# A change to a kernel

A Trainium2 kernel in Tile. Each change is traced through the code before it is run; then its result is given, and at the end why.

## The inputs

The reference program's inputs, by name, type and shape:

~~~text
L0_attn_x: float32 [1, 4096, 256]
L0_attn_Wq: float32 [256, 256]
L0_attn_bq: float32 [256]
L0_attn_Wk: float32 [256, 256]
L0_attn_bk: float32 [256]
L0_attn_Wv: float32 [256, 256]
L0_attn_bv: float32 [256]
L0_attn_Wo: float32 [256, 256]
L0_attn_bo: float32 [256]
L0_attn_dp_w1: float32 [256, 128]
L0_attn_dp_b1: float32 [128]
L0_attn_ln_g: float32 [128]
L0_attn_ln_b: float32 [128]
L0_attn_dp_w2: float32 [128, 1]
L0_attn_dp_b2: float32 [1]
L0_attn_g_w1: float32 [1, 16]
L0_attn_g_b1: float32 [16]
L0_attn_g_w2: float32 [16, 1]
L0_attn_g_b2: float32 [1]
L0_ffn_w_shared_in: float32 [256, 512]
L0_ffn_w_shared_out: float32 [256, 256]
L0_ffn_w1_shared: float32 [256, 512]
L0_ffn_w2: float32 [8, 256, 256]
L0_ffn_w_gate: float32 [256, 8]
L0_ffn_gate_bias: float32 [8]
L0_c: float32 [1, 256]
L0_wmod: float32 [256, 1536]
L1_attn_Wq: float32 [256, 256]
L1_attn_Wk: float32 [256, 256]
L1_attn_Wv: float32 [256, 256]
L1_attn_Wb: float32 [256, 4]
L1_attn_Wgamma: float32 [256, 4]
L1_attn_rot_logit: float32 [4]
L1_attn_conv_q: float32 [256, 4]
L1_attn_conv_k: float32 [256, 4]
L1_attn_conv_v: float32 [256, 4]
L1_attn_o_norm_w: float32 [64]
L1_attn_Wo: float32 [256, 256]
L1_attn_frac_conv_w: float32 [4, 256, 2]
L1_attn_frac_gate_w: float32 [256, 1]
L1_attn_frac_gate_b: float32 [1]
L1_attn_mixer_norm_w: float32 [256]
L1_ffn_weight_q: int8 [256, 256]
L1_ffn_weight_scale: float32 [256]
L1_ffn_bias: float32 [256]
L1_c: float32 [1, 256]
L1_wmod: float32 [256, 1536]
~~~

## The kernel

This version passes the check below. Parts that the changes do not touch are left out, as marked.

~~~python
from contextlib import ExitStack
import concourse.bass as bass
import concourse.tile as tile
from concourse import mybir
from concourse._compat import with_exitstack
F32 = mybir.dt.float32
F32R = mybir.dt.float32r
BF16 = mybir.dt.bfloat16
I8 = mybir.dt.int8
I32 = mybir.dt.int32
AF = mybir.ActivationFunctionType
ALU = mybir.AluOpType
AX = mybir.AxisListType
PSUM = bass.MemoryType.PSUM
P = 128
S = 4096
C = 256
NT = S // P
NB = S // 512
# ... lines 20 to 22 left out
AHEAD = 4
HIGH = -4096
# ... lines 25 to 29 left out
C_QK = 0
C_KQ = C_QK + P
C_N = C_KQ + P
# ... lines 33 to 45 stand in the diff
    a, b = i[:, None], i[None, :]
    chunk = (a // 32) == (b // 32)
    k = np.zeros((P, K_N), np.float32)
    k[:, K_ID : K_ID + P] = np.eye(P)
# ... lines 50 to 59 left out
    ang = np.arange(S, dtype=f)[:, None] * freq[None, :]
# ... lines 61 to 83 left out
class _Net:
    def __init__(self, ctx, tc, a, out):
        self.ctx, self.tc, self.nc, self.a, self.out = ctx, tc, tc.nc, a, out
        self.n = 0
    def t(self, pool, shape, tag, dt=F32, bufs=None):
        self.n += 1
        more = {} if bufs is None else {"bufs": bufs}
        return pool.tile(shape, dt, tag=tag, name=f"{tag}_{self.n}", **more)
# ... lines 92 to 95 left out
    def cols(self, pool, vec, n, tag):
# ... lines 97 to 107 left out
    def mm(self, out, lhsT, rhs, start=True, skip=False):
        self.tc.keep_in_program_order(
            self.nc.tensor.matmul(out, lhsT, rhs, start=start, stop=True, skip_group_check=skip)
        )
# ... lines 112 to 116 left out
        self.ident = self.k[:, K_ID : K_ID + P]
# ... lines 118 to 121 left out
    def modulations(self, wp, pp):
# ... lines 123 to 134 left out
        eye = self.ident.unsqueeze(1)
        self.mods = [{}, {}]
        def load(layer, two):
            cols = slice(512 * two, 512 * two + 512)
            src = self.a[f"L{layer}_wmod"].rearrange("(k p) n -> p k n", p=P)
            nc.sync.dma_start(out=wms[layer][:, :, cols], in_=src[:, :, cols])
        def made(layer, two):
# ... lines 142 to 145 left out
            for n, name in enumerate((("sa", "ca"), ("ga", "sb"), ("cb", "gb"))[two]):
                row = ps[:, C * n : C * n + C]
# ... lines 148 to 150 left out
                col = self.t(cp, [P, 2], f"{name}{layer}")
                own = self.o[:, 26, :].rearrange("p (k q) -> p k q", k=2)
# ... lines 153 to 161 left out
                if layer == 1 and name in ("sb", "cb"):
                    wide = self.t(cp, [P, C], f"{name}r")
# ... lines 164 to 176 left out
    def attention(self):
# ... lines 178 to 183 left out
        dp = self.ctx.enter_context(tc.tile_pool(name="halves", bufs=1, space=bass.MemoryType.DRAM))
# ... lines 185 to 187 left out
        for at in (C_QK, C_KQ):
# ... lines 189 to 196 left out
        with ExitStack() as c:
# ... lines 198 to 205 left out
            self.early = e(tc.tile_pool(name="early", bufs=2))
# ... lines 207 to 228 left out
        steps, need, first, order, ahead = self.steps, self.need, self.first, self.order, self.ahead
# ... lines 230 to 240 left out
        values, tail = None, None
        later, count = [], 0
# ... lines 243 to 271 left out
        cols = slice(0, S) if b is None else slice(512 * b, 512 * (b + 1))
# ... lines 273 to 280 left out
        cols = slice(512 * T, 512 * (T + 1))
# ... lines 282 to 289 left out
    def attn_inputs(self):
        nc, tc, a = self.nc, self.tc, self.a
        gate = self.t(self.ctx_attn, [P, NT], "gate")
        with tc.tile_pool(name="aw", bufs=1) as wp, tc.tile_pool(name="ain", bufs=2) as ip, tc.tile_pool(
# ... lines 294 to 365 left out
                def by_channel(k):
                    ps = self.t(pp, [P, 512], "ps")
                    for s in range(4):
                        self.tp(ps[:, s * P : (s + 1) * P], x4[:, s, k * P : (k + 1) * P], self.ident)
                    nc.scalar.activation(
                        hT[:, k, :], ps, AF.Identity, bias=m["sa"][:, k : k + 1], scale=m["ca"][:, k : k + 1]
                    )
# ... lines 373 to 393 left out
                def gates():
                    pg = self.t(pp, [P, 4], "ps")
                    for s in range(4):
                        self.mm(pg[:, s : s + 1], more["g16"][:, s * P : (s + 1) * P], gw2)
                    self.dv(nc.vector.tensor_copy(glog[:, 4 * b : 4 * b + 4], pg))
# ... lines 399 to 473 left out
    def values(self, n):
        return self.vall[:, n, 0 : 16 * 17].rearrange("p (h d) -> p h d", d=17)[:, :, 0:16]
    def maxima(self, g, T, k):
# ... lines 477 to 479 left out
        pieces = []
        def add(pair, tiles, reduced, masked=False):
# ... lines 482 to 531 left out
        def halves():
            nm = self.t(self.rowp, [P, 4, 4], "nm")
            self.dv(nc.vector.tensor_reduce(nm, mx[:, :, :, 0 : 2 + T], AX.X, ALU.max, negate=True))
            hi = pad[:, :, 0, :]
# ... lines 536 to 553 left out
    def weighted(self, g, T):
# ... lines 555 to 561 left out
        def times_values(n, es, half):
            parts, at = [], 0
# ... lines 564 to 566 left out
            if len(parts) == 1:
                j, lo, w, at = parts[0]
                parts = [(j, lo, w // 2, at), (j, lo + w // 2, w // 2, at + w // 2)]
            some = parts[: len(parts) // 2] if half == 0 else parts[len(parts) // 2 :]
            for i, (j, lo, w, at) in enumerate(some):
                for h in range(4):
                    head = 17 * (4 * g + h)
                    self.mm(
# ... lines 575 to 578 left out
                        skip=True,
# ... lines 580 to 585 left out
        def logits(n, es, pair):
# ... lines 587 to 592 left out
            for j, lo, w in units[n]:
                for par, ps in enumerate(pss):
                    rows = slice(64 * par, 64 * par + 50)
                    self.mm(
# ... lines 597 to 600 left out
                        skip=masked,
# ... lines 602 to 607 left out
        for n in range(len(units)):
            es = []
            yield (
                [lambda n=n, es=es, pair=pair: logits(n, es, pair) for pair in range(2)],
                lambda half, n=n, es=es: times_values(n, es, half),
# ... lines 613 to 615 left out
        ps = self.t(self.ps_m, [P, 2, 512], "m")
# ... lines 617 to 631 left out
    def mixture(self):
        nc, tc = self.nc, self.tc
        with ExitStack() as c:
            e = c.enter_context
            self.mw = e(tc.tile_pool(name="mw", bufs=1))
            self.ms = e(tc.tile_pool(name="ms", bufs=2))
            self.xp = e(tc.tile_pool(name="mx", bufs=3))
            self.pa = e(tc.tile_pool(name="mpa", bufs=4, space=PSUM))
            self.pb = e(tc.tile_pool(name="mpb", bufs=4, space=PSUM))
            self.xd = self.t(self.dram, [NB, P, 4, C], "xd")
            self.xs = {0: self.t(self.xp, [P, 4, C], "x")}
            self.load_x(1)
            self.w["2"] = [self.t(self.mw, [P, 2, 8, C], f"w2{k}", F32R) for k in range(2)]
            so = self.t(self.mw, [P, 2, C], "wso")
            nc.sync.dma_start(out=so, in_=self.w["so"])
            self.w["so"] = so
            for n, f in enumerate(self.before_experts(0)):
                f()
# ... lines 650 to 656 stand in the diff
                ahead = self.before_experts(b + 1) if b + 1 < NB else []
                slots = [0, 0, 1, 2, 3, 5, 7, 7, 9, 10, 10, 11, 12, 13, 14, 15, 16, 17]
                for n, f in enumerate(self.experts(b)):
# ... lines 660 to 744 stand in the diff
        self.dv(nc.vector.tensor_scalar(cut.bitcast(I32), full.bitcast(I32), HIGH, None, ALU.bitwise_and))
        nc.scalar.copy(high, cut)
        self.dv(nc.gpsimd.tensor_tensor(low, full, cut, ALU.subtract))
    def mixture_vectors(self):
        nc, a, cp = self.nc, self.a, self.const
        m = self.mods[0]
# ... lines 751 to 757 left out
        def kept(to, src, shape, op, by):
            t = self.t(self.early, [P, 512], "full")
            flat = t[:, 0 : shape[0] * shape[1]]
            wide = flat.rearrange("p (k n) -> p k n", k=shape[0])
            nc.sync.dma_start(out=wide, in_=src)
            nc.gpsimd.tensor_tensor(wide, wide, by.unsqueeze(1).to_broadcast([P, *shape]), op)
            nc.sync.dma_start(out=to, in_=wide)
# ... lines 765 to 767 left out
        xs = a["L0_attn_x"].rearrange("o (n p) c -> p (o n) c", p=P)
        for n in (0, 2):
            kept(x0[:, n : n + 2, :], xs[:, n : n + 2, :], (2, C), ALU.add, bo)
    def mixture_early(self):
# ... lines 772 to 776 left out
        pieces = []
# ... lines 778 to 782 left out
    def split(self, src, high, low):
        nc = self.nc
        full = self.t(self.early, [P, 512], "full")
        nc.sync.dma_start(out=full, in_=src)
        cut = self.t(self.early, [P, 512], "cut")
# ... lines 788 to 790 left out
    def split_expert(self, pool, k, e):
        nc, w = self.nc, self.w
        src = self.a["L0_ffn_w2"][e : e + 2, k * P : (k + 1) * P, :].rearrange("e p c -> p e c")
        full = self.t(pool, [P, 512], "full")
        nc.sync.dma_start(out=full.rearrange("p (e c) -> p e c", e=2), in_=src)
        gb2 = self.mods[0]["gb"].unsqueeze(1).to_broadcast([P, 2, C])
        wide = full.rearrange("p (e c) -> p e c", e=2)
        nc.vector.tensor_tensor(wide, wide, gb2, ALU.mult)
        cut = self.t(pool, [P, 512], "cut")
# ... lines 800 to 803 left out
    def before_experts(self, b):
        nc, sp, w, m = self.nc, self.ms, self.w, self.mods[0]
        x4 = self.xs[b]
        oT = self.t(sp, [P, 2, 512], "oT", bufs=1)
        hT = self.t(sp, [P, 2, 512], "hT", bufs=1)
# ... lines 809 to 818 left out
        xn = self.t(sp, [P, 4, C], "xn", bufs=1)
# ... lines 820 to 829 left out
        def projected(half):
# ... lines 831 to 835 left out
            two = slice(2 * half, 2 * half + 2)
# ... lines 837 to 852 left out
        def by_channel(k):
            ps = self.t(self.pa, [P, 512], "a")
            for s in range(4):
                self.tp(ps[:, s * P : (s + 1) * P], xn[:, s, k * P : (k + 1) * P], self.ident)
            nc.scalar.activation(
                hT[:, k, :], ps, AF.Identity, bias=m["sb"][:, k : k + 1], scale=m["cb"][:, k : k + 1]
            )
            self.halves(hT[:, k], hs[:, 0, k], hs[:, 1, k])
        def wide(t):
            return t.unsqueeze(2).to_broadcast([P, 4, 8])
        def gate():
            pg = self.t(self.pa, [P, 4, 8], "a")
# ... lines 865 to 904 left out
        def hidden(i, hc, second):
            sums[second] = ps = self.t(self.pa, [P, 512], "a")
            cols = slice(second * C + hc * P, second * C + (hc + 1) * P)
            products = [(k, wi, hi) for k in range(2) for wi, hi in ((0, 0), (0, 1), (1, 0))]
# ... lines 909 to 919 left out
        pieces = [
# ... lines 921 to 936 left out
    def experts(self, b):
# ... lines 938 to 940 left out
        pieces = []
# ... lines 942 to 946 left out
        def pair(x, rows, s, ep):
            ps = self.t(self.pb, [P, 2, C], "b")
            products = [(k, hi, wi) for k in range(2) for hi, wi in ((0, 0), (0, 1), (1, 0))]
# ... lines 950 to 962 left out
        for s in range(4):
            x, rows = self.xs[b][:, s, :], slice(s * P, (s + 1) * P)
            pieces.append(lambda x=x, rows=rows: shared(x, rows))
            for ep in range(4):
                pieces.append(lambda x=x, rows=rows, s=s, ep=ep: pair(x, rows, s, ep))
        return pieces
    def layer1(self):
        nc, tc, a = self.nc, self.tc, self.a
        with ExitStack() as c:
            e = c.enter_context
            self.wp = wp = e(tc.tile_pool(name="lw", bufs=1))
            self.sp = e(tc.tile_pool(name="ls", bufs=2))
            self.kept = e(tc.tile_pool(name="lk", bufs=KEPT))
            self.xp = e(tc.tile_pool(name="lx", bufs=4))
            self.dp = e(tc.tile_pool(name="ld", bufs=2, space=bass.MemoryType.DRAM))
# ... lines 978 to 987 stand in the diff
                nc.gpsimd.memset(u, 0.0)
# ... lines 989 to 999 stand in the diff
            ahead = 0.0
            for at in back:
                if at is not None:
                    alone(at)
                ahead += RATE
                while ahead >= 1.0:
                    next(front, None)
                    ahead -= 1.0
    def stream(self, parts):
        waiting = []
        def later(n, f, quiet=False):
            waiting.append([n, f, quiet])
        def due(step):
            for w in waiting:
                w[0] -= step
            while any(w[0] <= 0 for w in waiting):
                w = next(w for w in waiting if w[0] <= 0)
# ... lines 1017 to 1020 left out
        for at in parts(later):
            yield at
            yield from due(1)
        while waiting:
            yield from due(1)
    def layer1_weights(self):
        nc, a, wp = self.nc, self.a, self.wp
        m = self.mods[1]
# ... lines 1029 to 1031 left out
        w["bg"] = self.t(wp, [P, 2, 9], "bg")
        for src, lo, hi in (("Wb", 0, 4), ("Wgamma", 4, 8), ("frac_gate_w", 8, 9)):
            nc.sync.dma_start(
                out=w["bg"][:, :, lo:hi], in_=a["L1_attn_" + src].rearrange("(k p) n -> p k n", p=P)
            )
        w["bgb"] = self.t(wp, [P, 9], "bgb")
        nc.vector.memset(w["bgb"], 0.0)
# ... lines 1039 to 1054 stand in the diff
        w["unmix"] = self.t(wp, [P, 4], "unmix")
        nc.vector.tensor_scalar(w["unmix"], w["mix"], -1.0, 1.0, ALU.mult, ALU.add)
        w["o"] = self.weight(wp, a["L1_attn_Wo"], C, "Wo")
        onw = self.t(wp, [P, 1], "onw")
        for half in range(2):
            nc.sync.dma_start(
                out=onw[64 * half : 64 * half + 64, :],
# ... lines 1062 to 1068 left out
        words = self.t(self.sp, [P, 2, C // 4], "gs", I32)
# ... lines 1070 to 1073 left out
        for k in range(2):
            ps = self.t(self.pf, [P, C], "f", BF16)
# ... lines 1076 to 1079 left out
            nc.vector.tensor_copy(w["qT"][:, k, :], ps)
        w["wsg"] = self.rows(wp, a["L1_ffn_weight_scale"], C, "wsg")
        nc.vector.tensor_tensor(w["wsg"], w["wsg"], m["gb"], ALU.mult)
# ... lines 1083 to 1104 stand in the diff
    def norm_block(self, b):
        nc, sp = self.nc, self.sp
        x4 = self.xs[b]
        st = self.t(sp, [P, 4, 6], "nst")
        mv = self.t(sp, [P, 4, 2], "nmv")
        rs = self.t(sp, [P, 4], "nrs")
        nm = self.t(sp, [P, 4], "nnm")
        def statistics(ss):
            for s in ss:
                self.dv(nc.vector.bn_stats(st[:, s, :], x4[:, s, :]))
            for s in ss:
                self.dv(nc.vector.bn_aggr(mv[:, s, :], st[:, s, :]))
        def roots():
            ve = self.t(sp, [P, 4], "nve")
            self.dv(nc.vector.tensor_scalar(ve, mv[:, :, 1], LN_EPS, None, ALU.add))
            nc.gpsimd.tensor_tensor(rs, ve, self.mhalf[:, 0:4], ALU.pow)
        def apply():
            self.dv(nc.vector.scalar_tensor_tensor(nm, mv[:, :, 0], -1.0, rs, ALU.mult, ALU.mult))
            self.xn = xn = self.t(sp, [P, 4, C], "nxn", bufs=1)
            for s in range(4):
                nc.scalar.activation(
                    xn[:, s, :], x4[:, s, :], AF.Identity, bias=nm[:, s : s + 1], scale=rs[:, s : s + 1]
                )
        return [lambda: statistics((0, 1)), lambda: statistics((2, 3)), roots, apply]
    def tp(self, out, src, ident):
        self.tc.keep_in_program_order(self.nc.tensor.transpose(out, src, ident))
    def dv(self, ins):
        self.tc.keep_in_program_order(ins)
    def mma(self, out, lhsT, rhs, k, n):
# ... lines 1134 to 1158 stand in the diff
        )
# ... lines 1160 to 1166 stand in the diff
        yield None
        gc = self.t(sp, [P, 4, 4, 4], "gc", bufs=1)
        for s in range(4):
            nc.gpsimd.tensor_tensor(
                gc[:, s],
                bg[:, s, 4:8].unsqueeze(2).to_broadcast([P, 4, 4]),
                w["masks"][:, D_CH : D_CH + 4].unsqueeze(1).to_broadcast([P, 4, 4]),
                ALU.mult,
            )
        self.blocks[b] = blk = {"bg": bg, "trig": trig}
# ... lines 1177 to 1213 stand in the diff
            turn = blk["trig"][:, s, 32 * z : 32 * z + 32].unsqueeze(1).to_broadcast([P, 4, 32])
            nc.gpsimd.tensor_tensor(cs[:, z], turn, mix, ALU.mult)
        rot = self.t(sp, [P, 2, 4, 64], "rot")
        for h in range(4):
            nc.scalar.activation(rot[:, :, h, :], qk[:, :, h, :], AF.Identity, scale=w["unmix"][:, h : h + 1])
        by = [self.t(sp, [P, 8, 32, 2], f"by{z}", bufs=1) for z in range(2)]
        rot8 = rot.rearrange("p i h d -> p (i h) d")
        kept["rot"] = rot
        def turning():
            for z in range(2):
                self.dv(
                    nc.vector.tensor_tensor(
                        by[z].rearrange("p (i h) f two -> p i (h f) two", i=2),
                        qk.rearrange("p i h (f two) -> p i (h f) two", two=2),
                        cs[:, z]
                        .rearrange("p h f -> p (h f)")
                        .unsqueeze(1)
# ... lines 1231 to 1235 left out
        def turned():
            t = self.t(sp, [P, 8, 64], "turned", bufs=1)
            self.dv(
                nc.vector.tensor_tensor(t[:, :, 0:32], by[0][:, :, :, 0], by[1][:, :, :, 1], ALU.subtract)
            )
            self.dv(nc.vector.tensor_tensor(t[:, :, 32:64], by[1][:, :, :, 0], by[0][:, :, :, 1], ALU.add))
            self.dv(nc.vector.tensor_tensor(rot8, rot8, t, ALU.add))
            kept["sq"] = t
            nc.scalar.activation(t, rot8, AF.Square)
        def lengths():
            ss = self.t(sp, [P, 8], "ss")
            self.dv(nc.vector.tensor_reduce(ss, kept.pop("sq"), AX.X, ALU.add))
# ... lines 1248 to 1252 left out
            for h in range(4):
                nc.scalar.activation(kk[:, h, :], rot[:, 1, h, :], AF.Identity, scale=rk[:, h : h + 1])
        later(1, turning, quiet=True)
# ... lines 1256 to 1289 stand in the diff
        def mixed():
            self.dv(nc.vector.scalar_tensor_tensor(mixer, mixer, rg, w["gmw"], ALU.mult, ALU.mult))
            x = self.xs[b][:, s, :]
# ... lines 1293 to 1299 stand in the diff
        ps = self.t(self.pf, [P, 2, 2, P], "f")
        for src, out in ((kept["rot"][:, 0], ps[:, 0]), (kept["kk"], ps[:, 1])):
            for pair in range(2):
                self.tp(
                    out[:, pair, :],
                    src[:, 2 * pair : 2 * pair + 2, :].rearrange("p h d -> p (h d)"),
                    self.ident,
                )
        nc.scalar.copy(qT, ps[:, 0])
        nc.scalar.copy(kT, ps[:, 1])
        kept.update(qT=qT, kT=kT)
    def products(self, n, later):
        nc, sp, kept = self.nc, self.sp, self.tiles[n]
        b, t = divmod(n, 4)
        if t == 0:
            self.Ls = self.t(sp, [P, 32, 32], "Ls")
        beta = self.blocks[b]["bg"][:, t, 0:4]
        ps = [self.t(self.pf, [P, 2, P], "f") for _ in range(2)]
        for pair in range(2):
            for par in range(2):
                rows = slice(64 * par, 64 * par + 64)
                self.mm(ps[par][:, pair, :], kept["kT"][rows, pair, :], kept["kT"][rows, pair, :])
        L = self.t(sp, [P, 4, P], "L", bufs=1)
        for h in range(4):
            pair, par = divmod(h, 2)
            nc.scalar.activation(L[:, h, :], ps[par][:, pair, :], AF.Identity, scale=beta[:, h : h + 1])
        flat = self.t(self.dp, [32 * 513], "dL")
        dL = flat[0 : 32 * 512].rearrange("(i c h j) -> i c h j", c=4, h=4, j=32)
        diagonal = flat.rearrange("(i z) -> i z", z=513)[:, 0:512].rearrange("i (c h z) -> i c h z", c=4, h=4)
        for c in range(4):
            at = slice(32 * c, 32 * c + 32)
            nc.sync.dma_start(out=dL[:, c], in_=L[at, :, at])
        for c in range(4):
            nc.sync.dma_start(out=diagonal[:, c, :, 0:1], in_=beta[32 * c : 32 * c + 32, :].unsqueeze(2))
        for e in range(2):
            at = 64 * e + 16 * t
            nc.sync.dma_start(out=self.Ls[at : at + 16], in_=dL.rearrange("i c h j -> (c h) i j"))
        if t == 3:
            self.solve(b, later)
    def solve(self, b, later):
        nc, sp, Ls = self.nc, self.sp, self.Ls
        T = self.t(sp, [P, 16, 32], "T", bufs=1)
        nc.gpsimd.memset(T, 0.0)
        for e in range(2):
            half = slice(64 * e, 64 * e + 64)
# ... lines 1345 to 1348 left out
        def column(j):
# ... lines 1350 to 1360 left out
            self.dv(nc.vector.tensor_tensor(below, below, step[:, 0:m, 0:n], ALU.subtract))
        def last():
            column(30)
            dU = self.t(self.dp, [4, 4, 4, 32, 32], "dU")
# ... lines 1365 to 1369 left out
            for t in range(4):
                for c in range(4):
                    at = slice(32 * c, 32 * c + 32)
                    nc.sync.dma_start(
                        out=self.U[(4 * b + t) % 6][at, :, at], in_=dU[t, c].rearrange("h j r -> j h r")
                    )
# ... lines 1376 to 1382 stand in the diff
        self.columns = self.columns[n:]
    def backs(self, later):
        for n in range(NT):
            if n == 0:
                self.from_inverse(0)
                yield 0
            yield from self.scan(n, later)
            for at, f, quiet in (
# ... lines 1391 to 1405 left out
        nc, kept = self.nc, self.tiles[n]
        U = self.U[n % 6]
        ps = self.t(self.pf, [P, 4, P], "f")
# ... lines 1409 to 1418 left out
    def scan(self, n, later):
        nc, sp, kept = self.nc, self.sp, self.tiles[n]
        u, wT, gm = kept["u"], kept["w"], self.blocks[n // 4]["gm"][:, n % 4]
        kept["states"] = []
        kept["ut"] = ut = self.t(sp, [P, 4, 64], "ut")
        for c in range(4):
            rows = slice(32 * c, 32 * c + 32)
            state = self.state
            kept["states"].append(state)
            pw = self.t(self.pw, [P, 2, 512], "w")
            for pair in range(2):
                for par in range(2):
                    half = slice(64 * par, 64 * par + 64)
                    self.mm(pw[rows, par, 64 * pair : 64 * pair + 64], wT[half, pair, rows], state[half, pair, :])
            gs = self.t(sp, [P, 2, 64], "gs")
            for pair in range(2):
                nc.scalar.activation(
                    gs[:, pair, :], state[:, pair, :], AF.Identity, scale=gm[:, pair, c : c + 1]
                )
            self.solving(3)
            self.dv(
                nc.vector.tensor_tensor(
                    ut[rows].rearrange("p (a b) d -> p a b d", b=2),
                    u[rows].rearrange("p (a b) d -> p a b d", b=2),
                    pw[rows, :, 0:128].rearrange("p b (a d) -> p a b d", d=64),
                    ALU.subtract,
# ... lines 1445 to 1447 left out
            yield b if (c == 2 and n + 1 < NT) else None
            if c == 2 and n + 1 < NT:
                self.from_inverse(n + 1)
                yield None
            for pair in range(2):
                for par in range(2):
                    h = 2 * pair + par
                    self.mm(
                        pw[64 * par : 64 * par + 64, 0, 128 + 64 * pair : 192 + 64 * pair],
                        kept["kk"][rows, h, :],
                        ut[rows, h, :],
                    )
            self.state = self.t(sp, [P, 2, 64], "S", bufs=7)
            self.solving()
            self.dv(
                nc.vector.tensor_tensor(
                    self.state, gs, pw[:, 0, 128:256].rearrange("p (a d) -> p a d", d=64), ALU.add
                )
            )
            yield None
    def weights(self, n):
        nc, kept = self.nc, self.tiles[n]
        ps = [self.t(self.pf, [P, 2, P], "f") for _ in range(2)]
        for pair in range(2):
            for par in range(2):
                rows = slice(64 * par, 64 * par + 64)
                self.mm(ps[par][:, pair, :], kept["kT"][rows, pair, :], kept["qT"][rows, pair, :])
        self.solving()
        kept["A"] = A = self.t(self.sp, [P, 4, P], "A")
        mask = self.w["masks"][:, D_INC : D_INC + P].unsqueeze(1).to_broadcast([P, 2, P])
        for par, ps in enumerate(ps):
# ... lines 1479 to 1481 left out
    def outputs(self, n):
        nc, sp, kept = self.nc, self.sp, self.tiles[n]
        po = self.t(self.pw, [P, 2, 512], "o")
        for c in range(4):
            rows = slice(32 * c, 32 * c + 32)
            for pair in range(2):
                for par in range(2):
                    half = slice(64 * par, 64 * par + 64)
# ... lines 1490 to 1499 left out
        for h in range(4):
            pair, par = divmod(h, 2)
            self.mm(
# ... lines 1503 to 1506 left out
                skip=True,
# ... lines 1508 to 1512 left out
        nc, sp, kept = self.nc, self.sp, self.tiles[n]
# ... lines 1514 to 1522 left out
        self.dv(nc.vector.scalar_tensor_tensor(os_, os_, 1.0 / 64, kept["eps"], ALU.mult, ALU.add))
        kept["ro"] = self.power(sp, os_, 4, "ro")
    def normed_outputs(self, n):
        nc, kept = self.nc, self.tiles[n]
# ... lines 1527 to 1536 left out
        nc, kept = self.nc, self.tiles[n]
        ps = self.t(self.pf, [P, 2, P], "f")
# ... lines 1539 to 1544 left out
        kept = self.tiles[n]
# ... lines 1546 to 1549 left out
        nc, sp, kept = self.nc, self.sp, self.tiles[n]
# ... lines 1551 to 1560 left out
        nc, sp, kept, m = self.nc, self.sp, self.tiles[n], self.mods[1]
# ... lines 1562 to 1568 left out
        self.dv(nc.vector.tensor_reduce(am, y, AX.X, ALU.max, apply_absolute_value=True))
# ... lines 1570 to 1572 left out
        nc, sp, kept = self.nc, self.sp, self.tiles[n]
# ... lines 1574 to 1581 left out
        nc, kept = self.nc, self.tiles[n]
        ps = self.t(self.pf, [P, 2, P], "f", BF16)
# ... lines 1584 to 1588 left out
        kept = self.tiles[n]
# ... lines 1590 to 1593 left out
        nc, kept = self.nc, self.tiles.pop(n)
# ... lines 1595 to 1602 left out
def two_layers(ctx: ExitStack, tc: tile.TileContext, a: dict, out: bass.AP):
    net = _Net(ctx, tc, a, out)
    net.setup()
    net.dram = ctx.enter_context(tc.tile_pool(name="kept", bufs=1, space=bass.MemoryType.DRAM))
    net.right = ExitStack()
    net.o = net.t(net.right.enter_context(tc.tile_pool(name="heads", bufs=1, side="right")), [P, NT, C], "o")
    net.keys = net.right.enter_context(tc.tile_pool(name="keys", bufs=1, side="right"))
    with tc.tile_pool(name="attn", bufs=1) as ap_:
# ... lines 1611 to 1614 left out
_OUTS = [((1, S, C), "float32")]
# ... lines 1616 to 1630 left out
    shape, dtype = _OUTS[0]
# ... lines 1632 to 1636 left out
~~~

## The check

Each version is built for the chip and then run in the instruction-level simulator with its race detector on. The run must end, and the outputs must be finite and agree with the reference within bounds. A version can fail by a data race, a semaphore race, a deadlock, NaN or inf, wrong values, a read of memory that it has not written, or a refusal by the build. The simulator fills memory that was never written with NaN and refuses most reads of bytes that still belong to an earlier tile. Tile gives a tile its slot at its first write; tiles of one tag take their slots in the order in which the code first writes them, while other ready work may be reordered; a deadlock over slots is found when the kernel is built. The race detector takes semaphore waits and drains, with what follows from them, as order. Queue order serves between TensorE's matmuls and transposes, except in the row-tile case below; on another engine it does not order a compute instruction's write after an earlier compute instruction's read, whatever the distance. It also counts as data races, when nothing orders them, two engines on one PSUM bank and 32-partition quadrant, reads included; two matmuls from different row tiles of one tiling mode into one bank and quadrant; and two Pool instructions in which different Q7 cores both read or both write the same 16 partitions, the cores being counted from each operand's start partition. A wait on an engine's compute instruction covers its earlier compute instructions. Most reads of SBUF or PSUM bytes last written under another tensor's name are refused, padding included.

## Change 1, to the kernel above

~~~diff
--- before.py
+++ after.py
@@ -33,13 +33,10 @@
 D_INC = 0
 D_CH = D_INC + P
 D_N = D_CH + 4
-LEAD = 21
-RATE = 48 / 60
-KEPT = 9
-A_N = 4 * 2 * 2 * 512
-B_W = {3: 384, 2: 384, 1: 384, 0: 256}
-B_AT = {3: A_N, 2: A_N + 4 * 384, 1: A_N + 8 * 384, 0: A_N + 12 * 384}
-W_N = A_N + 12 * 384 + 4 * 256
+LEAD = 11
+RATE = 35 / 60
+KEPT = 8
+KINDS = ("m", "q", "k", "v")
 def _constants():
     import numpy as np
     i = np.arange(P)
@@ -650,7 +647,8 @@
                 if 9 <= n < 13:
                     for k in range(2):
                         self.split_expert(self.ms, k, 2 * (n - 9))
-            taps = self.taps_in_weights()
+            self.taps_by_row()
+            pieces = []
             for b in range(NB):
                 if b + 2 < NB:
                     self.load_x(b + 2)
@@ -660,85 +658,82 @@
                     f()
                     while ahead and slots[-len(ahead)] <= n:
                         ahead.pop(0)()
-                    if b and n in (1, 4, 8) and taps:
-                        taps.pop(0)()
+                    if n % 2 and pieces:
+                        pieces.pop(0)()
                 nc.sync.dma_start(out=self.xd[b], in_=self.xs.pop(b))
                 if b == NB - 2:
                     self.right.close()
-                    self.taps = self.t(
-                        self.ctx.enter_context(tc.tile_pool(name="taps", bufs=1, side="right")),
-                        [P, W_N],
-                        "taps",
-                        F32R,
-                    )
-                    for at in range(0, W_N, 1728):
-                        nc.sync.dma_start(
-                            out=self.taps[:, at : at + 1728].bitcast(F32), in_=self.td[:, at : at + 1728]
-                        )
+                    pieces = self.front_weights()
     def load_x(self, b):
         self.xs[b] = x4 = self.t(self.xp, [P, 4, C], "x")
         xs = self.a["L0_attn_x"].rearrange("o (n p) c -> p (o n) c", p=P)
         self.nc.sync.dma_start(out=x4, in_=xs[:, 4 * b : 4 * b + 4, :])
-    def taps_in_weights(self):
-        nc, a, dp = self.nc, self.a, self.dram
-        self.td = td = self.t(dp, [P, W_N], "td")
-        taps = self.t(self.mw, [P, 3 * C, 4], "taps")
-        wide = self.t(self.mw, [P, 2, 3 * C], "wqkv")
-        for i, name in enumerate("qkv"):
-            cols = slice(C * i, C * i + C)
+    def taps_by_row(self):
+        nc, a = self.nc, self.a
+        self.rows_of = {}
+        for name in "qkv":
+            self.rows_of[name] = t = self.t(self.mw, [P, C, 4], "taps" + name)
             nc.sync.dma_start(
-                out=taps[:, cols, :].rearrange("p c t -> p (c t)"),
+                out=t.rearrange("p c t -> p (c t)"),
                 in_=a["L1_attn_conv_" + name].rearrange("c t -> (c t)").partition_broadcast(P),
             )
+        self.rows_of["m"] = t = self.t(self.mw, [P, C, 2], "tapsm")
+        for i in range(4):
             nc.sync.dma_start(
-                out=wide[:, :, cols], in_=a["L1_attn_W" + name].rearrange("(k p) n -> p k n", p=P)
-            )
-        fw = self.t(self.mw, [P, 4, 2, 2], "fw")
+                out=t[32 * i : 32 * i + 32].rearrange("p c t -> p (c t)"),
+                in_=a["L1_attn_frac_conv_w"][i].rearrange("c t -> (c t)").partition_broadcast(32),
+            )
+        self.fw = fw = self.t(self.mw, [P, 4, 2, 2], "fw")
         nc.sync.dma_start(
             out=fw.rearrange("p i k t -> p (i k) t"),
             in_=a["L1_attn_frac_conv_w"].rearrange("i (k p) t -> p (i k) t", p=P),
         )
-        own = self.t(self.mw, [P, 2], "own")
-        self.dv(nc.vector.tensor_tensor(own, fw[:, 0, :, 1], fw[:, 1, :, 1], ALU.add))
-        for i in (2, 3):
-            self.dv(nc.vector.tensor_tensor(own, own, fw[:, i, :, 1], ALU.add))
-        self.dv(nc.vector.tensor_scalar(own, own, 2.0, None, ALU.add))
-        pieces = []
-        def kept(full, outs):
-            _, n, width = full.shape
-            cut = self.t(self.ms, [P, 512], "cut")[:, 0 : n * width].rearrange("p (n w) -> p n w", n=n)
+    def front_weights(self):
+        nc, tc, a = self.nc, self.tc, self.a
+        fp = self.fp = self.ctx.enter_context(tc.tile_pool(name="front", bufs=1, side="right"))
+        self.fx = self.ctx.enter_context(tc.tile_pool(name="shifts", bufs=4, side="right"))
+        self.wqkv = wqkv = self.t(fp, [P, 2, 2, 3 * C], "wqkv", F32R)
+        self.cw = cw = {kind: self.t(fp, [P, 8, 32], "cw" + kind) for kind in KINDS}
+        self.own = own = self.t(fp, [P, 2, P], "own")
+        self.rows_d = {}
+        zero = self.t(fp, [P, 2, 8], "zero")
+        nc.gpsimd.memset(zero, 0.0)
+        for kind in KINDS:
+            ahead = 8 if kind == "m" else 3
+            self.rows_d[kind] = d = self.t(self.dram, [C, ahead + S], "d" + kind)
+            nc.sync.dma_start(
+                out=d[:, 0:ahead].rearrange("(k p) n -> p k n", p=P), in_=zero[:, :, 0:ahead]
+            )
+        def projection(i, name):
+            full = self.t(self.ms, [P, 512], "full")
+            wide = full.rearrange("p (k n) -> p k n", k=2)
+            nc.sync.dma_start(out=wide, in_=a["L1_attn_W" + name].rearrange("(k p) n -> p k n", p=P))
+            cut = self.t(self.ms, [P, 512], "cut")
             self.dv(nc.vector.tensor_scalar(cut.bitcast(I32), full.bitcast(I32), HIGH, None, ALU.bitwise_and))
-            self.dv(nc.gpsimd.tensor_tensor(full, full, cut, ALU.subtract))
-            for half, of in enumerate((cut, full)):
-                for i in range(n):
-                    nc.sync.dma_start(out=td[:, outs[half][i] : outs[half][i] + width], in_=of[:, i, :])
-        def queries_keys(t, k):
-            full = self.t(self.ms, [P, 512], "full").unsqueeze(1)
-            self.dv(
-                nc.vector.tensor_tensor(full[:, 0], wide[:, k, 0:512], taps[:, 0:512, t], ALU.mult)
-            )
-            kept(full, [[512 * (4 * t + 2 * half + k)] for half in range(2)])
-        def values(t):
-            full = self.t(self.ms, [P, 512], "full").rearrange("p (k n) -> p k n", k=2)
-            by = taps[:, 512:768, t].unsqueeze(1).to_broadcast([P, 2, C])
-            self.dv(nc.vector.tensor_tensor(full, wide[:, :, 512:768], by, ALU.mult))
-            outs = [
-                [B_AT[t] + B_W[t] * (2 * half + k) + (P if k == 0 and t else 0) for k in range(2)]
-                for half in range(2)
-            ]
-            kept(full, outs)
-        def mixer(t):
-            full = self.t(self.ms, [P, 512], "full")[:, 0:C].rearrange("p (k n) -> p k n", k=2)
+            cols = slice(C * i, C * i + C)
+            two = cut.rearrange("p (k n) -> p k n", k=2)
+            nc.scalar.copy(wqkv[:, 0, :, cols], two)
+            self.dv(nc.gpsimd.tensor_tensor(wqkv[:, 1, :, cols], wide, two, ALU.subtract))
+        def taps(kind):
+            for t in range(4):
+                at = slice(32 * t, 32 * t + 32)
+                row = self.rows_of[kind][at, :, 0 if kind == "m" else t].rearrange("p (g c) -> p g c", c=32)
+                eye = self.ident[at, at].unsqueeze(1).to_broadcast([32, 8, 32])
+                self.dv(nc.vector.tensor_tensor(cw[kind][at], row, eye, ALU.mult))
+        def unshifted():
+            col = self.t(self.ms, [P, 2], "own")
+            fw = self.fw
+            self.dv(nc.vector.tensor_tensor(col, fw[:, 0, :, 1], fw[:, 1, :, 1], ALU.add))
+            for i in (2, 3):
+                self.dv(nc.vector.tensor_tensor(col, col, fw[:, i, :, 1], ALU.add))
+            self.dv(nc.vector.tensor_scalar(col, col, 2.0, None, ALU.add))
             for k in range(2):
-                col = own[:, k : k + 1] if t == 3 else fw[:, 2 - t, k, 0:1]
-                self.dv(nc.vector.tensor_scalar(full[:, k], self.ident, col, None, ALU.mult))
-            kept(full, [[B_AT[t] + B_W[t] * (2 * half + k) + C * k for k in range(2)] for half in range(2)])
-        for t in range(4):
-            pieces += [lambda t=t, k=k: queries_keys(t, k) for k in range(2)]
-            pieces.append(lambda t=t: values(t))
-            if t:
-                pieces.append(lambda t=t: mixer(t))
-        return pieces
+                self.dv(nc.vector.tensor_scalar(own[:, k, :], self.ident, col[:, k : k + 1], None, ALU.mult))
+        return (
+            [lambda i=i, name=name: projection(i, name) for i, name in enumerate("qkv")]
+            + [lambda kind=kind: taps(kind) for kind in KINDS]
+            + [unshifted]
+        )
     def halves(self, full, high, low):
         nc = self.nc
         cut = self.t(self.ms, [P, 512], "cut")
@@ -978,10 +973,8 @@
             self.pf = e(tc.tile_pool(name="lf", bufs=4, space=PSUM))
             self.pw = e(tc.tile_pool(name="lpw", bufs=1, space=PSUM))
             self.layer1_weights()
-            self.hT = self.t(wp, [P, 2, 8 + 512], "hT")
-            self.hh = self.t(wp, [P, 2, 2, 8 + 512], "hh", F32R)
-            nc.gpsimd.memset(self.hT[:, :, 0:8], 0.0)
-            nc.gpsimd.memset(self.hh[:, :, :, 0:8].bitcast(F32), 0.0)
+            self.hT = self.t(wp, [P, 2, 512], "hT")
+            self.hh = self.t(wp, [P, 2, 2, 512], "hh", F32R)
             self.load_block(0)
             self.U = [self.t(wp, [P, 4, P], f"U{i}") for i in range(6)]
             for u in self.U:
@@ -989,11 +982,12 @@
             self.state = self.t(self.sp, [P, 2, 64], "S", bufs=7)
             nc.vector.memset(self.state, 0.0)
             self.tiles, self.blocks, self.solved, self.columns = {}, {}, 0, []
+            self.shifts, self.conv = {}, {}
             front, back = self.stream(self.fronts), self.stream(self.backs)
             def alone(b):
                 while self.solved < b + 1:
                     next(front, None)
-                    self.solving()
+                    self.solving(3)
             alone(0)
             for _ in range(LEAD):
                 next(front, None)
@@ -1039,16 +1033,6 @@
         nc.sync.dma_start(out=w["bgb"][:, 8:9], in_=a["L1_attn_frac_gate_b"].partition_broadcast(P))
         w["ones"] = self.t(wp, [P, P], "ones")
         nc.gpsimd.memset(w["ones"], 1.0)
-        fw = self.t(wp, [P, 2, 2], "fw")
-        for i in range(2):
-            nc.sync.dma_start(
-                out=fw[:, i, :],
-                in_=a["L1_attn_frac_conv_w"][2 + i, :, 0].rearrange("(k p) -> p k", p=P),
-            )
-        w["far"] = self.t(wp, [P, 2, 2, P], "far")
-        for i in range(2):
-            for k in range(2):
-                nc.vector.tensor_scalar(w["far"][:, i, k, :], self.ident, fw[:, i, k : k + 1], None, ALU.mult)
         rl = self.rows(wp, a["L1_attn_rot_logit"], 4, "rl")
         w["mix"] = self.t(wp, [P, 4], "mix")
         nc.scalar.activation(w["mix"], rl, AF.Sigmoid)
@@ -1083,22 +1067,31 @@
         w["bgo"] = self.rows(wp, a["L1_ffn_bias"], C, "bgo")
         nc.vector.tensor_tensor(w["bgo"], w["bgo"], m["gb"], ALU.mult)
     def fronts(self, later):
-        nc = self.nc
         for f in self.norm_block(0):
             f()
+        for k in range(2):
+            yield from self.by_channels(0, k)
+        yield from self.gates(0, later)
+        yield from self.project(0)
         for b in range(NB):
-            yield from self.project(b, later)
+            more = b + 1 < NB
             for s in range(4):
-                if s == 2 and b + 1 < NB:
+                if s in (0, 2):
+                    yield from self.convolve(b, s // 2)
+                yield from self.mix(b, s, later)
+                n = 4 * b + s
+                later(3, lambda n=n: self.keys_by_channel(n))
+                later(4, lambda n=n: self.products(n, later))
+                if s == 1 and more:
                     self.load_block(b + 1)
-                    for k, f in enumerate(self.norm_block(b + 1)):
-                        later(4 + 2 * k, f, quiet=True)
-                yield from self.convolve(b, s, later)
-                n = 4 * b + s
-                later(4, lambda n=n: self.by_channel(n))
-                later(6, lambda n=n: self.products(n, later))
-            nc.gpsimd.tensor_copy(self.hT[:, :, 0:8], self.hT[:, :, 512:520])
-            nc.gpsimd.tensor_copy(self.hh[:, :, :, 0:8], self.hh[:, :, :, 512:520])
+                    for at, f in zip((1, 2, 3, 5), self.norm_block(b + 1)):
+                        later(at, f, quiet=True)
+                if s == 2 and more:
+                    for k in range(2):
+                        yield from self.by_channels(b + 1, k)
+            if more:
+                yield from self.gates(b + 1, later)
+                yield from self.project(b + 1)
     def load_block(self, b):
         self.xs[b] = x4 = self.t(self.xp, [P, 4, C], "x")
         self.nc.sync.dma_start(out=x4, in_=self.xd[b])
@@ -1134,25 +1127,33 @@
         self.tc.keep_in_program_order(
             self.nc.tensor.matmul(out, lhsT, rhs, start=(k == 0), stop=(k == n - 1))
         )
-    def project(self, b, later):
-        nc, w, m, sp = self.nc, self.w, self.mods[1], self.sp
+    def load_shifts(self, b, h, kind):
+        xs = self.t(self.fx, [P, 8, 256], "shifts")
+        self.shifts[kind] = xs
+        rows = self.rows_d[kind].rearrange("(g c) n -> c g n", c=32)
+        for i in range(4):
+            at = 512 * b + 256 * h + (8 - 2**i if kind == "m" else i)
+            self.nc.sync.dma_start(out=xs[32 * i : 32 * i + 32], in_=rows[:, :, at : at + 256])
+    def by_channels(self, b, k):
+        nc, m, sp = self.nc, self.mods[1], self.sp
         xn, hT, hh = self.xn, self.hT, self.hh
-        for k in range(2):
-            ps = self.t(self.pf, [P, 512], "f")
-            for s in range(4):
-                self.tp(ps[:, s * P : (s + 1) * P], xn[:, s, k * P : (k + 1) * P], self.ident)
-            nc.scalar.activation(
-                hT[:, k, 8:520], ps, AF.Identity, bias=m["sa"][:, k : k + 1], scale=m["ca"][:, k : k + 1]
-            )
-            cut = self.t(sp, [P, 512], "cut", bufs=1)
-            self.dv(
-                nc.vector.tensor_scalar(
-                    cut.bitcast(I32), hT[:, k, 8:520].bitcast(I32), HIGH, None, ALU.bitwise_and
-                )
-            )
-            nc.scalar.copy(hh[:, 0, k, 8:520], cut)
-            nc.gpsimd.tensor_tensor(hh[:, 1, k, 8:520], hT[:, k, 8:520], cut, ALU.subtract)
-            yield None
+        ps = self.t(self.pf, [P, 512], "f")
+        for s in range(4):
+            self.tp(ps[:, s * P : (s + 1) * P], xn[:, s, k * P : (k + 1) * P], self.ident)
+        nc.scalar.activation(
+            hT[:, k], ps, AF.Identity, bias=m["sa"][:, k : k + 1], scale=m["ca"][:, k : k + 1]
+        )
+        at = 8 + 512 * b
+        nc.sync.dma_start(out=self.rows_d["m"][k * P : (k + 1) * P, at : at + 512], in_=hT[:, k])
+        cut = self.t(sp, [P, 512], "pT")
+        self.dv(nc.vector.tensor_scalar(cut.bitcast(I32), hT[:, k].bitcast(I32), HIGH, None, ALU.bitwise_and))
+        nc.scalar.copy(hh[:, 0, k], cut)
+        nc.gpsimd.tensor_tensor(hh[:, 1, k], hT[:, k], cut, ALU.subtract)
+        if k == 1:
+            self.load_shifts(b, 0, "m")
+        yield None
+    def gates(self, b, later):
+        nc, w, sp, hT = self.nc, self.w, self.sp, self.hT
         trig = self.t(sp, [P, 4, 64], "trig")
         nc.sync.dma_start(
             out=trig, in_=self.a["const_trig"].rearrange("(n p) f -> p n f", p=P)[:, 4 * b : 4 * b + 4, :]
@@ -1160,7 +1161,7 @@
         pg = self.t(self.pf, [P, 4, 9], "f")
         for s in range(4):
             for k in range(2):
-                self.mma(pg[:, s, :], hT[:, k, 8 + s * P : 8 + (s + 1) * P], w["bg"][:, k, :], k, 2)
+                self.mma(pg[:, s, :], hT[:, k, s * P : (s + 1) * P], w["bg"][:, k, :], k, 2)
         bg = self.t(sp, [P, 4, 9], "bgs")
         self.dv(nc.vector.tensor_tensor(bg, pg, w["bgb"].unsqueeze(1).to_broadcast([P, 4, 9]), ALU.add))
         nc.scalar.activation(bg, bg, AF.Sigmoid)
@@ -1177,37 +1178,61 @@
         def gammas():
             pgm = self.t(self.pf, [P, 4, 2, 2, 4], "f")
             self.mm(pgm.rearrange("p s a b c -> p (s a b c)"), w["ones"], gc.rearrange("p s h c -> p (s h c)"))
-            blk["gm"] = gm = self.t(sp, [P, 4, 2, 4], "gm", bufs=3)
+            blk["gm"] = gm = self.t(sp, [P, 4, 2, 4], "gm", bufs=4)
             for par in range(2):
                 half = slice(64 * par, 64 * par + 64)
                 nc.scalar.copy(gm[half], pgm[half, :, :, par, :])
         later(4, gammas)
-    def convolve(self, b, s, later):
+    def project(self, b):
+        nc = self.nc
+        halves = ((0, 0), (0, 1), (1, 0))
+        for i, kind in enumerate("qkv"):
+            for ch in range(2):
+                ps = self.t(self.pf, [P, 512], "f")
+                cols = slice(C * i + P * ch, C * i + P * ch + P)
+                for n, (k, (wi, hi)) in enumerate((k, z) for k in range(2) for z in halves):
+                    self.mma(ps, self.wqkv[:, wi, k, cols], self.hh[:, hi, k], n, 6)
+                pT = self.t(self.sp, [P, 512], "pT")
+                nc.scalar.copy(pT, ps)
+                at = 3 + 512 * b
+                nc.sync.dma_start(out=self.rows_d[kind][P * ch : P * ch + P, at : at + 512], in_=pT)
+                if ch:
+                    self.load_shifts(b, 0, kind)
+                yield None
+    def convolve(self, b, h):
+        nc = self.nc
+        for kind in KINDS:
+            xs, cw = self.shifts[kind], self.cw[kind]
+            ps = self.t(self.pf, [P, 2, 256], "f")
+            for k in range(2):
+                if kind == "m":
+                    self.mm(ps[:, k], self.own[:, k], self.hT[:, k, 256 * h : 256 * h + 256], skip=True)
+                for g in range(4):
+                    n = 4 * k + g
+                    self.mm(
+                        ps[32 * g : 32 * g + 32, k], cw[:, n], xs[:, n], start=kind != "m", skip=True
+                    )
+            self.conv[kind] = out = self.t(self.fp, [P, 2, 256], "conv" + kind)
+            if kind == "m":
+                nc.scalar.copy(out, ps)
+            else:
+                nc.scalar.activation(out, ps, AF.Silu)
+            if h == 0:
+                self.load_shifts(b, 1, kind)
+            yield None
+    def mix(self, b, s, later):
         nc, w, sp = self.nc, self.w, self.sp
         blk = self.blocks[b]
         bg = blk["bg"][:, s, :]
         kept = {}
         self.tiles[4 * b + s] = kept
-        halves = ((0, 0), (0, 1), (1, 0))
-        def shifted(half, k, t):
-            at = 8 + s * P - (3 - t)
-            return self.hh[:, half, k, at : at + P]
+        at = slice(P * (s % 2), P * (s % 2) + P)
         pqk = self.t(self.pf, [P, 2, C], "f")
-        for t in range(4):
+        for i, kind in enumerate("qk"):
             for k in range(2):
-                for wi, hi in halves:
-                    at = 512 * (4 * t + 2 * wi + k)
-                    self.mm(
-                        pqk.rearrange("p i c -> p (i c)"),
-                        shifted(hi, k, t),
-                        self.taps[:, at : at + 512],
-                        start=(t == 0 and k == 0 and (wi, hi) == (0, 0)),
-                        skip=True,
-                    )
-            if t < 3:
-                yield None
+                self.tp(pqk[:, i, P * k : P * k + P], self.conv[kind][:, k, at], self.ident)
         qk = self.t(sp, [P, 2, 4, 64], "qk", bufs=1)
-        nc.scalar.activation(qk.rearrange("p i h d -> p (i h d)"), pqk.rearrange("p i c -> p (i c)"), AF.Silu)
+        nc.scalar.copy(qk.rearrange("p i h d -> p (i h d)"), pqk.rearrange("p i c -> p (i c)"))
         cs = self.t(sp, [P, 2, 4, 32], "cs", bufs=1)
         mix = w["mix"].unsqueeze(2).to_broadcast([P, 4, 32])
         for z in range(2):
@@ -1256,34 +1281,16 @@
         later(2, turned, quiet=True)
         later(4, lengths, quiet=True)
         yield None
-        pvf = self.t(self.pf, [P, 4, P], "f")
-        flat = pvf.rearrange("p a c -> p (a c)")
-        for t in (3, 2, 1, 0):
+        pvm = self.t(self.pf, [P, 2, C], "f")
+        for i, kind in enumerate("vm"):
             for k in range(2):
-                lo = P if k or not t else 0
-                for wi, hi in halves:
-                    at = B_AT[t] + B_W[t] * (2 * wi + k)
-                    self.mm(
-                        flat[:, lo : lo + B_W[t]],
-                        shifted(hi, k, t),
-                        self.taps[:, at : at + B_W[t]],
-                        start=(t == 3 and k == 0 and (wi, hi) == (0, 0)),
-                        skip=True,
-                    )
-            yield None
-        for i in range(2):
-            for k in range(2):
-                at = 8 + s * P - 4 * (i + 1)
-                self.mm(
-                    pvf[:, 3 * k, :], self.hT[:, k, at : at + P], w["far"][:, i, k, :], start=False, skip=True
-                )
+                self.tp(pvm[:, i, P * k : P * k + P], self.conv[kind][:, k, at], self.ident)
         kept["v"] = v = self.t(self.kept, [P, 4, 64], "v")
-        nc.scalar.activation(v.rearrange("p h d -> p (h d)"), flat[:, P : 3 * P], AF.Silu)
+        nc.scalar.copy(v.rearrange("p h d -> p (h d)"), pvm[:, 0])
         mixer = self.t(sp, [P, C], "mixer", bufs=1)
         ssq = self.t(sp, [P, 1], "ssq")
-        two = mixer.rearrange("p (k c) -> p k c", k=2)
-        nc.scalar.activation(two, pvf[:, 0:4:3, :], AF.Square, accum_out=ssq)
-        nc.scalar.copy(two, pvf[:, 0:4:3, :])
+        nc.scalar.activation(mixer, pvm[:, 1], AF.Square, accum_out=ssq)
+        nc.scalar.copy(mixer, pvm[:, 1])
         nc.gpsimd.tensor_scalar(ssq, ssq, 1.0 / C, LN_EPS, ALU.mult, ALU.add)
         rg = self.power(sp, ssq, 1, "rg")
         nc.gpsimd.tensor_tensor(rg, rg, bg[:, 8:9], ALU.mult)
@@ -1293,7 +1300,7 @@
             nc.gpsimd.tensor_tensor(x, mixer, x, ALU.add)
         later(3, mixed, quiet=True)
         yield None
-    def by_channel(self, n):
+    def keys_by_channel(self, n):
         nc, kept = self.nc, self.tiles[n]
         qT = self.t(self.kept, [P, 2, P], "qT")
         kT = self.t(self.kept, [P, 2, P], "kT")
@@ -1376,7 +1383,7 @@
             self.solved += 1
         def begin():
             self.columns = [lambda j=j: column(j) for j in range(30)] + [last]
-        later(8, begin, quiet=True)
+        later(5, begin, quiet=True)
     def solving(self, n=2):
         for f in self.columns[:n]:
             f()
~~~

### Trace

1. The hunks in order.
- Constants: `LEAD` 21 to 11, `RATE` 48/60 to 35/60, `KEPT` 9 to 8. `KINDS` is new and the packed tap layout goes.
- `mixture`: `taps_by_row()` just before the block loop, `front_weights()` after block NB-2, its pieces popped on odd `n` of the last block.
- `taps_by_row`, `front_weights`: pools `front` (1) and `shifts` (4) on the right side, four DRAM tiles `rows_d`, the tiles `cw`, `own`, `wqkv`.
- `layer1`: `hT` and `hh` lose 8 leading columns, and `solving(3)` stands in `alone`. `far` goes.
- `fronts`: a new order of `by_channels`, `gates`, `project`, `convolve`, `mix`.
- New bodies: `load_shifts`, `by_channels`, `gates` (`gm` bufs 4), `project`, `convolve` (PSUM tag `f`), `mix` (transposes in place of convolution).
- `by_channel` is renamed, and `later(8, begin)` becomes 5.

2. Piece count. `experts(b)` returns 4 × (1 + 4) = 20 pieces, so odd `n` gives ten pops. There are 3 projections, 4 `taps` and `unshifted`, which is 8. All run in block NB-1, while `self.mw` and `self.ms` live. This closes.

3. Are the `taps` operands legal? At t=3, `self.rows_of[kind][at, :, 3]` is partitions 96..127, viewed as [32, 8, 32]. The eye `self.ident[at, at]` and the output `cw[kind][at]` also start at 96. Both SBUF inputs start in one quadrant, so the hang the Trainium skill describes in "VectorE: DVE Perf Modes" does not arise. The fill is cw[32t+c, g, c'] = tap(32g+c, t) where c = c'. For `m`, rows 32i..32i+31 hold `frac_conv_w[i]`.

4. Shifts and DRAM bounds. The q/k/v rows have 3 zero columns, and position x is stored at 3 + x. For b=0, h=0, i=0 the read is 0..255, positions -3..252, tap 0. For i=3 it is 3..258, position x itself. For b=7, h=1, i=3 it ends at 3584+256+3+256 = 4099, exactly 3 + S. For `m` the starts are 7, 6, 4, 0, giving shifts 1, 2, 4, 8. The removed code paired `fw` 0 with shift 1, 1 with 2, 2 with 4 and 3 with 8. The own term remains 2 plus the four second taps. Values agree.

5. Who writes these columns first? `zero` fills the pad. `project(b)` writes both 128-row halves before `if ch: self.load_shifts(b, 0, kind)`. `by_channels(b, 1)` runs after k=0 and writes its own rows before loading `m`. Half 1 for `m` ends at 7+512(b+1), inside what block b wrote. No unwritten byte is read. The DRAM accesses are through pool tiles, whose dependencies are tracked.

6. `shifts` slots. Block 0 fills four with m, q, k, v. `convolve(0, 0)` emits the `m` matmuls, then loads `m` half 1, whose slot is the one just read, and likewise q, k, v. Half 1 is read at s=2, and `by_channels(1, 1)` loads the next `m` after that. Each reuse follows its last reader in code. This closes.

7. PSUM bits in `convolve`. `ps` is [P, 2, 256] fp32, one bank. For `m`, `own` with start clears the bank and sets columns 0..255, then four groups of 32 partitions add. k=1 clears the bits again, but k=0 is complete and its data stay, as the skill's "PSUM" page states. For q, every group starts alone in quadrant g. K is 128 throughout, so these are column tiles of one row tile, in queue order. Only ScalarE reads, under Tile's waits.

8. Are `hT`, `hh`, `xn` overwritten early? `by_channels(b+1, k)` follows `convolve(b, 1)`, the last reader of `hT`, and `project(b)`, the last of `hh`. `apply` is queued at 5 after mix s=1: four convolve yields and the first yield of mix s=2 run it, before `by_channels`. This closes.

9. Order of the delayed pieces in `mix`. `lengths(n)` at 4 has 2 left after the second yield. `keys_by_channel` is queued then at 3 and `products` at 4, so `kk` exists before its read. For s=0 and s=1, adjacent, `lengths(0)` and `turned(1)` fall due at one yield. The earlier-queued `lengths(0)` runs first, so the one-slot `turned` is read before its next writer. `rot`, with two slots, is read by `keys_by_channel(0)` after the first convolve yield, before mix s=2.

10. `mixer` has bufs=1 and `mixed` is at 3. After mix s=0 it has 2 left, and 1 after mix s=1's first yield. Mix s=1 then writes its own `mixer` before `mixed(0)` is emitted. Is this a cycle? The new write is a ScalarE activation, not held in program order. It waits for `mixed(0)`, whose VectorE instruction is ordered after the VectorE work written before it. The printed steps on `ssq` are Pool steps without `dv`. The body of `power` is left out; a VectorE step there held in order would close a cycle. The printed `roots` does the same job with an unordered Pool `pow`. `pvm` meanwhile holds one of four `f` slots. No cycle appears in printed lines. At s=2, two `by_channels` yields come first, so there is no overlap.

11. Pace. Old front steps per block are 3 + 4·9 + 8 + 1 = 48, agreeing with 48/60. New: 2 + 1 + 6 + 8 + 8 + 8 + 1 = 34 against 35, so the front gains one step per block. `begin(b)` lies at 34b. Backs start at about 21, after ten more steps in `alone` and `LEAD` 11. `begin(1)` comes at back step 22, in tile 1. With 22 columns per tile, the 31 finish near tile 3, before `from_inverse(4)`, and `alone` guards that.

12. `U` has six entries. Solving block 1 overwrites `U[0]` and `U[1]`, whose reads in `from_inverse(0)` and `(1)` are emitted in or before scan 0. Block 7 begins near back step 372, tile 24.8, and ends near 26. `from_inverse(25)` is in scan 24. This closes.

13. `KEPT` = 8. `kT(31)` comes near back step 357 and needs `weights(23)` emitted, scan 23 ending near 354. `products(31)` follows near 360. `qT(31)` waits for `outputs(23)`, but `products` does not read `qT`, so a late release holds only a PSUM slot. The offsets in `backs` are left out. The margin is small but not negative. The `x` tiles, bufs=4, load at nearly the old pace.

14. Space. The right side goes from 55296 to 25664 + 32768 = 58432 bytes. `mw` loses 6144 and gains 2048. In layer 1, `far` (2048) goes, `pT` adds 2048 net of `cut`, and one slot per kept tag is saved. Growth is about nil, and the total cannot be formed.

15. Weighing. No certain fault is found. The riskiest new access is the one-slot `mixer` written before `mixed` reads the previous one. It is closed by the unordered ScalarE write and the Pool steps after it, with `power` unseen. A slot deadlock from pacing comes next. The forecast is a pass, with deadlock the main alternative.

Verdict before the run: it passes the check (chance of passing: 71 in 100).

### Result

The version deadlocked.

~~~text
DeadlockException: Deadlock detected!
Tile eps_8989_33651 (needed by I-33652, InstTensorScalarPtr from kernel.py::1276) is waiting for a slot of tag 'eps' of pool 'lk' (bufs=8); all of that tag's slots are held by eps_8372_31188, eps_8516_31748, eps_8567_31952, eps_8646_32284, eps_8697_32477, eps_8838_33047, eps_8891_33259, eps_8972_33578.
Tile kk_8990_33653 (needed by I-33654, InstActivation from kernel.py::1279) is waiting for a slot of tag 'kk' of pool 'lk' (bufs=8); all of that tag's slots are held by kk_8373_31190, kk_8517_31750, kk_8568_31954, kk_8647_32286, kk_8698_32479, kk_8839_33049, kk_8892_33261, kk_8973_33580.
If the tiles on a line above must be live at the same time, raise bufs= for their tag or give some of them another tag.
  line 1640, in kernel: with tile.TileContext(nc) as tc:
~~~

## Trying a fix

The message shows `eps_8989` and `kk_8990` waiting on pool `lk`, each tag's eight slots full. Counting yields, `lengths(31)` runs in front step 271: 68 before the backs, then 203 at 35/60, hence after back step 348. At fifteen back steps per tile (six likely from left-out pieces), scan 23 is unfinished, so `kk` and `eps` of tiles 23 to 30 are live. Reads of tile 23's come later in code, likely behind an instruction kept in order. Nine tiles need nine slots; `KEPT = 8` set this off. Step 13 weighed only `kT`, missing the quick drain after the last block. `keys_by_channel(31)` follows at once, so `qT` and `kT` need nine too. `v` does not: `from_inverse(23)` precedes it. One slot for `v` and one for `pT` pay for the space.

~~~diff
--- before.py
+++ after.py
@@ -36,5 +36,5 @@
 LEAD = 11
 RATE = 35 / 60
-KEPT = 8
+KEPT = 9
 KINDS = ("m", "q", "k", "v")
 def _constants():
@@ -1146,5 +1146,5 @@
         at = 8 + 512 * b
         nc.sync.dma_start(out=self.rows_d["m"][k * P : (k + 1) * P, at : at + 512], in_=hT[:, k])
-        cut = self.t(sp, [P, 512], "pT")
+        cut = self.t(sp, [P, 512], "pT", bufs=1)
         self.dv(nc.vector.tensor_scalar(cut.bitcast(I32), hT[:, k].bitcast(I32), HIGH, None, ALU.bitwise_and))
         nc.scalar.copy(hh[:, 0, k], cut)
@@ -1193,5 +1193,5 @@
                 for n, (k, (wi, hi)) in enumerate((k, z) for k in range(2) for z in halves):
                     self.mma(ps, self.wqkv[:, wi, k, cols], self.hh[:, hi, k], n, 6)
-                pT = self.t(self.sp, [P, 512], "pT")
+                pT = self.t(self.sp, [P, 512], "pT", bufs=1)
                 nc.scalar.copy(pT, ps)
                 at = 3 + 512 * b
@@ -1286,5 +1286,5 @@
             for k in range(2):
                 self.tp(pvm[:, i, P * k : P * k + P], self.conv[kind][:, k, at], self.ident)
-        kept["v"] = v = self.t(self.kept, [P, 4, 64], "v")
+        kept["v"] = v = self.t(self.kept, [P, 4, 64], "v", bufs=8)
         nc.scalar.copy(v.rearrange("p h d -> p (h d)"), pvm[:, 0])
         mixer = self.t(sp, [P, C], "mixer", bufs=1)
~~~

Tile 31 takes the ninth slot while 23 to 30 stay live, and no later tile follows. Against the passing kernel, layer 1 adds 3136 bytes on the right and 128 for `gm`; it drops 2048 for `far`, 1024 for `v` and about 224 for `hT`, `hh` and `fw`, so space should fit. One-slot `pT` waits only for earlier transfers and reads. The remaining risk is a fault in the last scans or in the simulator run, which the deadlock hid. Chance of passing: 73 in 100.

The patched version passed the check.

The pass confirms that the patch cures the slot deadlock for the check; it was not run on a chip. It gives up most of the cut in `KEPT`, and `pT` loses its two-slot overlap. "`qT` and `kT` need nine too" is not proven: no run tried those tags at eight with `kk` and `eps` at nine. That `from_inverse(23)` frees `v` was a guess at left-out lines.

## Why change 1 failed

The printed cycle closes on TensorE. `keys_by_channel(31)` transposes its `kept["kk"]` through `tp`, in program order and, by the count, ahead of scan 23's last `kept["kk"][rows, h, :]` matmuls. It waits for a slot that only those matmuls free. Where an engine's instructions are kept in program order, as TensorE's are here, a tag's slots must reach past the last reader held behind one that needs the new tile. Nine slots did so before the change; no run tried eight there.

On a chip. The build stops while the instructions are being ordered, so no program exists and nothing reaches a chip.

The trace in hindsight. Step 13 went wrong: "kT(31) comes near back step 357 ... The margin is small but not negative." It priced the last tile at the steady pace, although block 7 has no `by_channels` for a next block and the drain lets `lengths(31)` and `keys_by_channel(31)` fall in one front call.

The step also tested only `kT` and `qT`; the fix section's "weighed only `kT`" leaves out `qT`. It never asked when `lengths` writes `kk`, which is read until the last chunk of the scan, or when `kept["eps"]` is last read, which is later still. Step 15 ranked the one-slot `mixer` above pacing; the message names no `mixer` tile, and the patched version passed with `mixer` as it was. Step 10's "At s=2, two `by_channels` yields come first, so there is no overlap" is false for block 7: none come there, and tile 31's `mixer` is written in code before `mixed(30)`.

Step 12 priced the last block at the steady pace too: "Block 7 begins near back step 372". By step 11's start, `begin(7)` follows `products(31)` through the drain about 226 front steps past the first `begin`, near back step 351. That narrows the margin before the write of `U[1]`, although `from_inverse(25)` still appears to come first. These counts are estimates, since parts of `stream` and `backs` are not printed.

To carry over. When a change cuts slots or repaces two interleaved streams, compare the first write and last ordered reader of every tag in the pool for the last tile as well as a steady one, counting how the delay queue drains once its stream has ended.
